# A change to a kernel

A Trainium2 kernel in raw Bass. Each change is traced through the code before it is run; then its result is given, and at the end why.

## The inputs

From the reference program:

~~~python
kernel_name = 'mk_xattn_ffn_d1_seqx_r8_1ece05'
~~~

The reference program's inputs, by name, type and shape:

~~~text
x: float32 [16, 256, 128]
ctx_768: float32 [16, 64, 96]
L0_xattn_Wq: float32 [128, 128]
L0_xattn_bq: float32 [128]
L0_xattn_Wk: float32 [96, 128]
L0_xattn_bk: float32 [128]
L0_xattn_Wv: float32 [96, 128]
L0_xattn_bv: float32 [128]
L0_xattn_Wo: float32 [128, 128]
L0_xattn_bo: float32 [128]
L0_ffn_gate_w: float32 [64, 128]
L0_ffn_gate_bias: float32 [64]
L0_ffn_eg_w: float32 [64, 64, 128]
L0_ffn_eu_w: float32 [64, 64, 128]
L0_ffn_ed_w: float32 [64, 128, 64]
L0_ffn_sg_w: float32 [128, 128]
L0_ffn_su_w: float32 [128, 128]
L0_ffn_sd_w: float32 [128, 128]
~~~

## The kernel

This version passes the check below. Parts that the changes do not touch are left out, as marked.

~~~python
from contextlib import ExitStack
import numpy as np
import concourse.bass as bass
from concourse import mybir
F32 = mybir.dt.float32
BF16 = mybir.dt.bfloat16
I32 = mybir.dt.int32
U32 = mybir.dt.uint32
ALU = mybir.AluOpType
ACT = mybir.ActivationFunctionType
AX = mybir.AxisListType
P = 128
B = 16
TPB = 2
TOK = TPB * P
KV = 64
D = 128
DC = 96
NH = 16
DH = D // NH
HP = NH // 2
VW = 32
RG = 4
HR = NH // RG
CHUNK = 2 * TOK
E = 64
INTER = 64
G = 8
TOPK = 6
KHALF = TOPK // 2
QUAD = 4
SLOTS = 4
YS_SLOTS = 2
U = P // 2
MOST_OPENED = TOK // U
HALVES = P // U
PAGES = (E + B * TOK * TOPK // U) // HALVES
NQ = PAGES // QUAD
CODE, EXPERT = D, D + 1
PC = D + 2
FILL = B * TOK * TOPK // P // B
FIRST_FILL = PAGES % FILL
FILLS = PAGES // FILL
FILLS_AHEAD = 1 + (E // HALVES - FIRST_FILL) // FILL + 1
FIRST_SUM = E // HALVES // QUAD + 2 * FILL // QUAD + 3
FIRST_LOAD = FIRST_SUM + 2
FIRST_STORE = FIRST_SUM + 6
NO_CODE = 1000000
STRAIGHT = 2
SHARED_EARLY = 10
SCALE = 1.0 / float(np.sqrt(DH))
EPS = 1e-5
BIG = 3.0e38
TAKEN = -1.0e38
ROUTE_STEPS = 18
PLACE_STEPS = 31
VBUFS = 3
X_PIECES = ((0, 1), (1, 2), (2, 4), (4, 8), (8, 12), (12, 16))
CTX_PIECES = ((0, 1), (1, 2), (2, 6), (6, 16))
UPFRONT = 5
MADE = 13
POWER_AFTER = {}
def build(nc, x, ctx_cols, wq, bq, wk, bk, wv, bv, wo, bo, gate_cols, gate_bias, expert_gu, expert_d, shared_gu, shared_d, out, pages, results):
    with ExitStack() as ctx:
        def sb(name, shape, dt=F32):
            return ctx.enter_context(nc.sbuf_tensor(name, shape, dt))
        def ps(name, cols):
            return ctx.enter_context(nc.psum_tensor(name, [P, cols], F32))
        def sem(name):
            return ctx.enter_context(nc.semaphore(name))
        bank_s = ps("bank_s", RG * CHUNK)
        bank_q = ps("bank_q", 512)
        bank_o = ps("bank_o", 512)
        bank_r = ps("bank_r", 512)
        bank_w = ps("bank_w", 512)
        chunk = [bank_s[:, c * CHUNK:(c + 1) * CHUNK] for c in range(RG)]
        xt_ps = [bank_s[:, i * 512:(i + 1) * 512] for i in range(2)]
        gu_ps = [bank_s[:, i * 512:(i + 1) * 512] for i in range(2, 4)]
        w_gu = sb("w_gu", [P, E, 2 * INTER])
        w_d = sb("w_d", [HALVES * INTER, E, D])
        sgu_t = sb("sgu_t", [D, 2 * P])
        sg_t, su_t = sgu_t[:, 0:P], sgu_t[:, P:2 * P]
        sd_t = sb("sd_t", [P, D])
        x_all = sb("x_all", [P, B * TOK])
        xb = sb("xb", [P, B * TPB, D])
        ident = sb("ident", [P, P])
        before = sb("before", [P, P])
# ... lines 88 to 178 left out
        sh_act = [sb(f"sh_act{i}", [P, TOK]) for i in range(2)]
        sh_h = [sb(f"sh_h{i}", [P, TOK]) for i in range(2)]
        ys = [flat[:, 0:TPB * TOPK * D].rearrange("p (t k h) -> p t k h", t=TPB, k=TOPK)
              for flat in (p_t[:, :, :].rearrange("p c n -> p (c n)"), empty[:, :, :].rearrange("p r c -> p (r c)"))]
# ... lines 183 to 202 left out
        payload_x, place_ready, code_ready, digits_done, packed = sem("payload_x"), sem("place_ready"), sem("code_ready"), sem("digits_done"), sem("packed")
        scattered = [[sem(f"scattered{i}_{t}") for t in range(TPB)] for i in range(2)]
        page_in = [sem(f"page_in{j}") for j in range(SLOTS)]
        y_out = [sem(f"y_out{j}") for j in range(SLOTS)]
        pxt_done, pxt_ready, gu_done, act_ready, h_ready = sem("pxt_done"), sem("pxt_ready"), sem("gu_done"), sem("act_ready"), sem("h_ready")
        y_done, y_ready, h_zeroed = sem("y_done"), sem("y_ready"), sem("h_zeroed")
        gu_lower, gu_upper, d_lower, d_upper = sem("gu_lower"), sem("gu_upper"), sem("d_lower"), sem("d_upper")
        sh_in, sh_silu, sh_ready, sh_done, sh_added = sem("sh_in"), sem("sh_silu"), sem("sh_ready"), sem("sh_done"), sem("sh_added")
        sh_bank, sh_out = (bank_r, bank_w), (bank_q, bank_o)
        ys_in, ys_last = [sem(f"ys_in{j}") for j in range(YS_SLOTS)], sem("ys_last")
# ... lines 213 to 218 left out
        def line(ap):
            return ap.rearrange("(a n) -> a n", a=1)
        def col(ap):
            return ap.rearrange("(p a) -> p a", a=1)
        def quads_before(b):
            return min((E // HALVES + FILL * (b + 1)) // QUAD, NQ)
        def on(n):
            return 0 <= n < B
        def norms(b):
            return slice(0 if on(b + 3) else TPB, 2 * TPB if on(b - 2) else TPB)
        def any_norm(b):
            return on(b + 3) or on(b - 2)
        FIRST_BODY, BODIES_END = -3, B + 3
        def filling(b):
            return 1 <= b <= 2
        block = ctx.enter_context(nc.Block())
        @block.sync
        def _(sp):
            def load_x(i):
                part = slice(TPB * X_PIECES[i][0], TPB * X_PIECES[i][1])
                sp.dma_start(xb[:, part, :], x_v[:, part, :]).then_inc(x_in[i], 16)
            def load_ctx(i):
                part = slice(CTX_PIECES[i][0], CTX_PIECES[i][1])
                sp.dma_start(ctx_t[:, part, :], ctx_cols[:, part, :]).then_inc(ctx_in[i], 16)
            def load_experts(w):
                part = slice(4 * w, 4 * w + 4)
                sp.dma_start(w_gu[:, part, :], expert_gu[:, part, :]).then_inc(experts_in, 16)
                for h in range(HALVES):
                    sp.dma_start(w_d[h * INTER:(h + 1) * INTER, part, :], expert_d[:, part, :]).then_inc(experts_in, 16)
            def prefill(k):
                sp.wait_ge(prefilled, 16 * (k + 1))
                sp.dma_start(fill_v[bass.ds(k, 1), :, :].rearrange("k p c -> (k p) c"),
                             empty[:, :, :].rearrange("p r c -> p (r c)")).then_inc(prefilled, 16)
# ... lines 252 to 269 left out
            sp.dma_start(sgu_t[:, :], shared_gu).then_inc(shared_in, 16)
            sp.dma_start(sd_t[:, :], shared_d).then_inc(shared_in, 16)
            for w in range(B):
                sp.wait_ge(xn2_ready, TPB * (w + 1))
# ... lines 274 to 276 left out
            for i in range(2):
                for t in range(TPB):
                    sp.wait_ge(scattered[i][t], 16 * TOPK * B // 2)
            def load_results(b):
                landed = quads_before(b)
                for j in range(SLOTS):
                    sp.wait_ge(y_out[j], 16 * QUAD * ((landed - j + SLOTS - 1) // SLOTS))
                if b >= YS_SLOTS:
                    sp.wait_ge(summed, TPB * (b - YS_SLOTS + 1))
                tiles = slice(b * TPB, (b + 1) * TPB)
                if b < B - 1:
                    sp.dma_start(ys[b % YS_SLOTS], ys_v[:, tiles, :, :]).then_inc(ys_in[b % YS_SLOTS], 16)
                else:
                    sp.dma_start(ys[b % YS_SLOTS][:, :, 0:KHALF, :], ys_v[:, tiles, 0:KHALF, :]).then_inc(ys_in[b % YS_SLOTS], 16)
                    sp.dma_start(ys[b % YS_SLOTS][:, :, KHALF:, :], ys_v[:, tiles, KHALF:, :]).then_inc(ys_last, 16)
            def store_tile(n):
                sp.wait_ge(summed, n + 1)
                sp.dma_start(out_v[:, n:n + 1, :], xb[:, n:n + 1, :]).then_inc(out_done, 16)
            def store(b):
                sp.wait_ge(summed, TPB * (b + 1))
                sp.dma_start(out_v[:, b * TPB:(b + 1) * TPB, :], xb[:, b * TPB:(b + 1) * TPB, :]).then_inc(out_done, 16)
# ... lines 298 to 320 left out
        def _(pool):
# ... lines 322 to 350 left out
            def inverse_deviations(b):
                part = norms(b)
                pool.wait_ge(ve_done, b + 4)
                if b >= FIRST_BODY + 2:
                    if on(b + 3):
                        pool.wait_ge(xn_ready, TPB * (b + 2))
                    if b >= 4:
                        pool.wait_ge(xn2_ready, TPB * (b - 3))
                pool.tensor_tensor(rstd[b % 2][:, part], ve[:, part], minus_half[:, part], ALU.pow).then_inc(rstd_done, 1)
            def wait_payload(n, t):
                pool.wait_ge(place_ready, TPB * n + t + 1)
                pool.wait_ge(payload_x, TPB * n + t + 1)
                pool.wait_ge(prefilled, 16 * (n + FILLS_AHEAD))
            def scatter(n, t, first, after):
                wait_payload(n, t)
                for k in range(first, after):
                    pool.indirect_dma_start(out=pages[:, :], out_offset=bass.IndirectOffsetOnAxis(
                        ap=place_i[n % 2][t][:, k:k + 1], axis=0), in_=payload[n % 2][:, t, k, :],
                        in_offset=None).then_inc(scattered[n % 2][t], 16)
            def body(b):
                n = b - 3
# ... lines 372 to 385 left out
            def quads(i):
                for j in range(SLOTS):
                    q = i * SLOTS + j
                    pool.wait_ge(code_ready, q + 1)
                    pool.wait_ge(y_ready, q + 1)
                    for g in range(QUAD):
                        pool.indirect_dma_start(out=results[:, :], out_offset=bass.IndirectOffsetOnAxis(
                            ap=codes[q % (2 * SLOTS)][:, g:g + 1], axis=0), in_=y_s[j][:, g, :],
                            in_offset=None).then_inc(y_out[j], 16)
# ... lines 395 to 397 left out
        def _(act):
# ... lines 399 to 406 left out
            def copy(dst, src):
                return act.activation(dst, src, ACT.Copy)
            def transposed_x(n):
                act.wait_ge(xt_done, n + 1)
                copy(xn_t[:, :], bank_q[:, 0:TOK]).then_inc(xts_ready, 1)
            def evacuate_qk(n):
                act.wait_ge(qkv_done, n + 1)
                act.activation(q_t[n % 2][:, :], bank_q[:, 0:TOK], ACT.Identity, bias=bqs_s[:, 0:1], scale=SCALE).then_inc(q_ready, 1)
                for i in range(HR):
                    act.activation(k_exp[n % 2][:, i * KV:(i + 1) * KV], bank_q[:, TOK:TOK + KV], ACT.Identity,
                                   bias=bkm_s[:, i:i + 1], scale=mask_r[:, i:i + 1]).then_inc(kexp_ready, 1)
            def transposed_x2(n):
                act.wait_ge(x2t_done, n + 1)
                copy(x_all[:, n * TOK:(n + 1) * TOK], bank_r[:, 0:TOK]).then_inc(x2t_ready, 1)
            def transposed_max(b):
                act.wait_ge(mxt_done, b + 1)
                copy(minus_max_t[:, :], bank_s[:, RG * CHUNK - TOK:]).then_inc(mxt_ready, 1)
            def exps(b):
                if b > 0:
                    act.wait_ge(pv_done, b)
                for c in range(RG):
                    act.wait_ge(chunk_done, RG * b + c + 1)
                    act.activation(p_t[:, c, :], chunk[c], ACT.Exp).then_inc(p_ready, 1)
            def copy_raw(b):
                act.wait_ge(pv_done, b + 1)
                copy(o_raw[:, :, :].rearrange("p s q -> p (s q)"), bank_o[:, :]).then_inc(raw_ready, 1)
            def transposed_o(b):
                act.wait_ge(ot_done, b + 1)
                copy(o_t[:, :], bank_o[:, 0:TOK]).then_inc(ot_ready, 1)
            def half_tanh(n):
                act.wait_ge(logit_done, n + 1)
                act.activation(sig[:, :, :].rearrange("p t e -> p (t e)"), bank_r[:, TOK:TOK + TPB * E], ACT.Tanh,
                               scale=0.5).then_inc(sig_ready, 1)
            def evacuate_v(n):
                if n >= VBUFS:
                    act.wait_ge(pv_done, n - VBUFS + 1)
                for h in range(2):
                    rows = slice(h * KV, (h + 1) * KV)
                    copy(v_s[n % VBUFS][rows, :, h * (DH + 1):h * (DH + 1) + DH],
                         bank_q[rows, TOK + KV:TOK + KV + D].rearrange("p (a h d) -> p a h d", h=2, d=DH)[
                             :, :, h, :]).then_inc(vblk_ready, 1)
            def normalise(n, tile, dst, side, at, done):
                act.wait_ge(nmr_done, at + 4)
                for t in range(TPB):
                    c = tile + t
                    act.activation(dst[:, t, :], xb[:, TPB * n + t, :], ACT.Identity, bias=nmr[side][:, c:c + 1],
                                   scale=rstd[side][:, c:c + 1]).then_inc(done, 1)
            def normalise_x(n, side):
                normalise(n, 0, xn, side, n - 3, xn_ready)
            def normalise_x2(n, side):
                if n >= 2:
                    act.wait_ge(payload_x, TPB * (n - 1))
                normalise(n, TPB, xn2[side], side, n + 2, xn2_ready)
            def copy_ranks(n):
                act.wait_ge(ranks_done, n + 1)
                act.wait_ge(placed, PLACE_STEPS * n)
                copy(ranks[:, :, :].rearrange("p a e -> p (a e)"), bank_r[:, 0:(TPB + 1) * E]).then_inc(ranks_ready, 1)
            def fill_payload(n, side, t):
                act.wait_ge(xn2_ready, TPB * n + t + 1)
                act.wait_ge(scattered[n % 2][t], 16 * TOPK * (n // 2))
                copy(payload[n % 2][:, t, :, 0:D], xn2[side][:, t, :].unsqueeze(1).to_broadcast([P, TOPK, D])).then_inc(payload_x, 1)
            def body(b):
                side = b % 2
                if filling(b):
# ... lines 471 to 483 left out
                    evacuate_qk(b + 2)
                else:
                    if on(b + 2):
                        transposed_x(b + 2)
# ... lines 488 to 518 left out
            def page_x(q):
                act.wait_ge(pxt_done, q + 1)
                copy(pxt[q % 2][:, :], xt_ps[q % 2]).then_inc(pxt_ready, 1)
            def page_result(q):
                j = q % SLOTS
                act.wait_ge(y_done, q + 1)
                if q >= SLOTS:
                    act.wait_ge(y_out[j], 16 * QUAD * (q // SLOTS))
                copy(y_s[j][:, :, :], y_ps[q % 2][:, :].rearrange("p (g h) -> p g h", g=QUAD)).then_inc(y_ready, 1)
            upper_experts = {}
            def fetch_gu_upper(q):
                act.wait_ge(packed, q + 1)
                v = nc.values_load(expert_i[q % SLOTS][U:U + 1, 0:1], engines=(mybir.EngineType.Activation,), min_val=0,
                                   max_val=E ** QUAD - 1,
                                   skip_runtime_bounds_check_because="it packs four results of max_index over E experts")
                upper_experts[q] = [(v // E ** g) % E for g in range(QUAD)]
                if q >= 2:
                    act.wait_ge(gu_done, q - 1)
                for g, e in enumerate(upper_experts[q]):
                    copied = copy(gu_now[q % 2][:, g, 1, :], w_gu[:, bass.ds(e, 1), :].rearrange("p e i -> p (e i)"))
                copied.then_inc(gu_upper, 1)
            def fetch_d_upper(q):
                if q >= 3:
                    act.wait_ge(y_done, q - 2)
                for g, e in enumerate(upper_experts.pop(q)):
                    copied = copy(d_now[q % 3][INTER:2 * INTER, g, :],
                                  w_d[INTER:2 * INTER, bass.ds(e, 1), :].rearrange("p e h -> p (e h)"))
                copied.then_inc(d_upper, 1)
            def quad(q):
                act.wait_ge(gu_done, q + 1)
                if q > 0:
                    act.wait_ge(h_ready, HALVES * q)
                act.activation(s_act[:, :, :, :].rearrange("p g h t -> p (g h t)"), gu_ps[q % 2][0:INTER, :], ACT.Silu).then_inc(act_ready, 1)
                if q + 1 < NQ:
                    page_x(q + 1)
                if q < STRAIGHT:
                    fetch_d_upper(q + 1)
                    page_result(q)
                    fetch_gu_upper(q + 2)
                    if q == STRAIGHT - 1:
                        fetch_d_upper(q + 2)
                else:
                    if q > STRAIGHT:
                        page_result(q - 1)
                    if q + 2 < NQ:
                        fetch_gu_upper(q + 2)
                        fetch_d_upper(q + 2)
            def shared(b):
                act.wait_ge(sh_in, b + 1)
                if b >= 2:
                    act.wait_ge(sh_ready, b - 1)
                act.activation(sh_act[b % 2][:, :], sh_bank[b % 2][:, 0:TOK], ACT.Silu).then_inc(sh_silu, 1)
            for b in range(B):
                shared(b)
            act.wait_ge(experts_in, 48 * B)
            page_x(0)
            fetch_gu_upper(0)
            fetch_d_upper(0)
            fetch_gu_upper(1)
            for q in range(NQ):
                quad(q)
            page_result(NQ - 1)
        @block.vector
        def _(dve):
            dve.memset(empty[:, :, :], 0.0).then_inc(empty_zeroed, 1)
            dve.wait_ge(empty_zeroed, 1)
            dve.memset(empty[:, :, CODE:CODE + 1].bitcast(I32), NO_CODE).then_inc(empty_ready, 1)
            dve.wait_ge(made, MADE)
            dve.memset(fill[:, :], 0.0)
            dve.memset(ones_h[:, :], 1.0)
            for g in range(QUAD):
                dve.memset(digit[:, g:g + 1], float(E ** g))
            for j in range(2):
                dve.memset(h_t[j][:, :, :, :], 0.0).then_inc(h_zeroed, 1)
            dve.memset(minus_max[:, :, :], 0.0)
            for r in range(RG):
                rows = slice(r * VW, (r + 1) * VW)
                dve.tensor_copy(pick[rows, :, :], ident[rows, r * VW:r * VW + HR].unsqueeze(2).to_broadcast([VW, HR, KV]))
            dve.tensor_reduce(mask_r[:, :], head_mask[:, :].rearrange("p (r i) -> p i r", r=RG), AX.X, ALU.add)
            dve.memset(next_page[1][:, :], float(E)).then_inc(dve_made, 1)
            def x_tile(i):
                return xb[:, bass.ds(i, 1), :].rearrange("p t h -> p (t h)")
            def stats(n, t, st, st_done):
                dve.bn_stats(st[:, t, :], x_tile(TPB * n + t)).then_inc(st_done, 1)
            def aggregate(st, mv, mv_done):
                for t in range(TPB):
                    dve.bn_aggr(mv[:, t, :], st[:, t, :]).then_inc(mv_done, 1)
            def maxima(b, j):
                dve.tensor_reduce(minus_max[:, j, :].rearrange("p (r i) -> p r i", r=RG)[:, :, 0:HR],
                                  bank_s[:, :].rearrange("p (r t i k) -> p r t i k", r=RG, t=TPB, k=KV)[:, :, j, :, :], AX.X,
                                  ALU.max, negate=True).then_inc(mx_done, 1)
            def routing(n, fillers):
                at = {}
                def chained(name, ins):
                    at[name] = len(at) + 1
                    ins.then_inc(route, 1)
                def after(name):
                    dve.wait_ge(route, n * ROUTE_STEPS + at[name])
                def filler():
                    if fillers:
                        fillers.pop(0)()
                dve.wait_ge(sig_ready, n + 1)
                chained("score", dve.scalar_tensor_tensor(out=score[:, :, :], in0=sig[:, :, :], scalar=0.5,
                                                          in1=gb_half[:, :].unsqueeze(1).to_broadcast([P, TPB, E]),
                                                          op0=ALU.mult, op1=ALU.add))
                after("score")
                chained("groups", dve.tensor_reduce(grp[:, :, 0:G], score[:, :, :].rearrange("p t (g e) -> p t g e", g=G),
# ... lines 626 to 646 left out
                after(("top", 1))
                chained("sum", dve.tensor_reduce(wsum[:, :], top[:, :, 8 - TOPK:8], AX.X, ALU.add))
                for t in range(TPB):
                    chained(("chosen", t), dve.match_replace(msk_rep[:, t, :], top[:, t, :], msk[:, t, :], -BIG))
                    chained(("index", t), dve.max_index(top_at[:, t, :], top[:, t, :], msk[:, t, :]))
                after("sum")
                chained("divisor", dve.tensor_scalar(wsum[:, :], wsum[:, :], 1e-8, None, ALU.add))
                after(("chosen", 1))
                dve.tensor_scalar(chosen[:, :, :], msk_rep[:, :, 0:E], TAKEN, None, ALU.is_lt).then_inc(chosen_ready, 1)
# ... lines 656 to 662 left out
            def place_step(n, name, ins):
                places_at.setdefault(name, len(places_at) + 1)
                ins.then_inc(placed, 1)
            def after_place_step(n, name):
                dve.wait_ge(placed, PLACE_STEPS * n + places_at[name])
            def find_rows(n):
# ... lines 669 to 673 left out
                if n > 0:
                    dve.wait_ge(placed, PLACE_STEPS * n)
                chained("filled_to", dve.tensor_tensor(filled_to[:, :], ranks[:, TPB, :], fill[:, :], ALU.add))
                chained("rank", dve.tensor_tensor(rank[:, :, :], ranks[:, 0:TPB, :], both(fill), ALU.add))
                for t in range(TPB):
                    dve.wait_ge(scattered[n % 2][t], 16 * TOPK * (n // 2))
                chained("expert", dve.tensor_copy(pay[:, :, :, EXPERT].bitcast(U32), top_at[:, :, 8 - TOPK:8]))
                after("filled_to")
# ... lines 682 to 684 left out
                chained("row_here", dve.scalar_tensor_tensor(out=row[:, :, :], in0=rank[:, :, :], scalar=-float(U),
                                                             in1=both(base2), op0=ALU.add, op1=ALU.add))
                after("full")
                more = full
                for m in range(2, MOST_OPENED + 1):
                    chained(("opens", m), dve.scalar_tensor_tensor(out=opens[:, :], in0=filled_to[:, :], scalar=float(m * U),
                                                                   in1=more[:, :], op0=ALU.is_gt, op1=ALU.add))
                    more = opens
                    after(("opens", m))
                chained("pages", dve.tensor_tensor_scan(next_page[n % 2][:, :], opens[:, :], zeros[:, :],
                                                        next_page[1 - n % 2][:, E - 1:E], ALU.add, ALU.add))
                chained("fill", dve.scalar_tensor_tensor(out=fill[:, :], in0=opens[:, :], scalar=-float(U),
                                                         in1=filled_to[:, :], op0=ALU.mult, op1=ALU.add))
                after("pages")
                chained("first", dve.tensor_tensor(first[:, :], next_page[n % 2][:, :], opens[:, :], ALU.subtract))
                code = pay[:, :, :, CODE].bitcast(I32)
                chained("code", dve.tensor_scalar(code, code, 2 * TOK * TOPK, None, ALU.add))
                after("first")
                chained("jump", dve.scalar_tensor_tensor(out=jump[:, :], in0=first[:, :], scalar=float(U),
                                                         in1=base2[:, :], op0=ALU.mult, op1=ALU.subtract))
                chained("on", dve.scalar_tensor_tensor(out=base2[:, :], in0=opens[:, :], scalar=float(U), in1=base2[:, :],
                                                       op0=ALU.mult, op1=ALU.add))
                after("jump")
                chained("jumped", dve.scalar_tensor_tensor(out=jumped[:, :, :], in0=rank[:, :, :], scalar=float(U),
                                                           in1=both(jump), op0=ALU.is_ge, op1=ALU.mult))
                chained("move", dve.tensor_tensor(move[:, :], jump[:, :], full[:, :], ALU.mult))
                after("jumped")
                chained("row", dve.tensor_tensor(row[:, :, :], row[:, :, :], jumped[:, :, :], ALU.add))
                after("move")
                chained("base2", dve.tensor_tensor(base2[:, :], base2[:, :], move[:, :], ALU.add))
            def pick_rows(n, t):
                if t == 0:
                    after_place_step(n, "row")
                for k in range(TOPK):
                    place_step(n, ("pick", t, k), dve.scalar_tensor_tensor(
                        out=picked[:, k, :], in0=iota_e[:, :], scalar=expert_f[:, t, k:k + 1], in1=row[:, t, :],
                        op0=ALU.is_equal, op1=ALU.mult, accum_out=place[:, t, k:k + 1]))
                assert t == 0 or len(places_at) == PLACE_STEPS
            def places_to_int(n, t):
                after_place_step(n, ("pick", t, TOPK - 1))
                dve.tensor_copy(place_i[n % 2][t][:, :], place[:, t, :]).then_inc(place_ready, 1)
            pv = bank_o[:, :].rearrange("p (a e) -> p a e", e=VW)[:, :, 0:2 * (DH + 1)].rearrange("p a (v e) -> p a v e", e=DH + 1)
            def sum_inverse(b):
                dve.wait_ge(back_done, b + 1)
                dve.reciprocal(rsum[:, :].rearrange("p (a v) -> p a v", v=2), pv[:, :, :, DH]).then_inc(rsum_done, 1)
            def divide_by_sum(b):
                dve.wait_ge(rsum_done, b + 1)
                dve.tensor_tensor(o_s[:, :, :].rearrange("p (a v) d -> p a v d", v=2), pv[:, :, :, 0:DH],
                                  rsum[:, :].rearrange("p (a v) -> p a v", v=2).unsqueeze(3).to_broadcast([P, TPB * HP, 2, DH]),
                                  ALU.mult).then_inc(o_ready, 1)
            def add_attention(b):
                dve.wait_ge(wo_done, b + 1)
                xt = xb[:, bass.ds(TPB * b, TPB), :]
                dve.tensor_tensor(xt, bank_o[:, TOK:2 * TOK].rearrange("p (t h) -> p t h", h=D), xt, ALU.add).then_inc(x2_done, 1)
            def residual_stats(n):
                for t in range(TPB):
                    stats(n, t, st2, st2_done)
            def first_stats(n, t):
                for i, (start, after) in enumerate(X_PIECES):
                    if n == start and t == 0:
                        dve.wait_ge(x_in[i], 16)
                if t == 0 and n > 0:
                    dve.wait_ge(mv1_done, TPB * n)
                stats(n, t, st1, st1_done)
            def deviations(b):
                part = norms(b)
                if on(b + 3):
                    dve.wait_ge(mv1_done, TPB * (b + 4))
                if on(b - 2):
                    dve.wait_ge(mv2_done, TPB * (b - 1))
                if b > FIRST_BODY:
                    dve.wait_ge(rstd_done, b + 3)
                dve.tensor_scalar(ve[:, part], mv[:, part, 1], EPS, None, ALU.add).then_inc(ve_done, 1)
            def shifts(b):
                part = norms(b)
                dve.wait_ge(rstd_done, b + 4)
                dve.scalar_tensor_tensor(out=nmr[b % 2][:, part], in0=mv[:, part, 0], scalar=-1.0, in1=rstd[b % 2][:, part],
                                         op0=ALU.mult, op1=ALU.mult).then_inc(nmr_done, 1)
            def both_maxima(b):
                dve.wait_ge(scores_done, b + 1)
                for j in range(TPB):
                    maxima(b, j)
            def places_first(b):
                shifts(b)
                if on(b - 3):
                    find_rows(b - 3)
                    for t in range(TPB):
                        pick_rows(b - 3, t)
                        places_to_int(b - 3, t)
                both_maxima(b)
                sum_inverse(b - 1)
                divide_by_sum(b - 1)
# ... lines 777 to 792 left out
            def body(b):
                nothing = lambda: None
                if filling(b):
                    places_first(b)
                    fillers = [nothing]
                else:
                    maxima_first(b)
                    fillers = [(lambda: places_to_int(b - 3, 1)) if on(b - 3) else nothing]
                if on(b + 4):
                    fillers += [nothing, lambda: first_stats(b + 4, 0), nothing, lambda: first_stats(b + 4, 1)]
# ... lines 803 to 835 left out
            dve.wait_ge(out_in, 48)
            dve.tensor_scalar(bv_rep[:, :], wo_s[:, :], 0.0, bv_s[:, 0:1], ALU.mult, ALU.add).then_inc(bvrep_ready, 1)
            body(FIRST_BODY + 2)
            dve.wait_ge(bias_done, 1)
            dve.tensor_tensor(bias_s[:, :, :], bank_o[:, 0:TPB * D].rearrange("p (t h) -> p t h", h=D),
                              bo_s[:, :].unsqueeze(1).to_broadcast([P, TPB, D]), ALU.add).then_inc(bias_ready, 1)
            dve.wait_ge(gate_in, 32)
            dve.tensor_scalar(gb_half[:, :], gb_s[:, :], 0.5, None, ALU.add)
            for b in range(FIRST_BODY + 3, BODIES_END):
                body(b)
            def pack_experts(q):
                j = q % SLOTS
                dve.wait_ge(page_in[j], 16 * (q // SLOTS + 1))
                if q > 0:
                    dve.wait_ge(packed, q)
                if q >= SLOTS:
                    dve.wait_ge(gu_upper, q - SLOTS + 1)
                dve.tensor_tensor(digits[:, :], pg[j][:, :, EXPERT].bitcast(I32), digit[:, :], ALU.mult).then_inc(digits_done, 1)
                dve.wait_ge(digits_done, q + 1)
                with nc.allow_low_precision(reason="whole numbers below 2 ** 24 are exact in float32"):
                    dve.tensor_reduce(expert_i[j][:, :], digits[:, :], AX.X, ALU.add).then_inc(packed, 1)
            lower_experts = {}
            def fetch_gu_lower(q):
                dve.wait_ge(packed, q + 1)
                v = nc.values_load(expert_i[q % SLOTS][0:1, 0:1], engines=(mybir.EngineType.DVE,), min_val=0,
                                   max_val=E ** QUAD - 1,
                                   skip_runtime_bounds_check_because="it packs four results of max_index over E experts")
                lower_experts[q] = [(v // E ** g) % E for g in range(QUAD)]
                if q >= 2:
                    dve.wait_ge(gu_done, q - 1)
                for g, e in enumerate(lower_experts[q]):
                    copied = dve.tensor_copy(gu_now[q % 2][:, g, 0, :], w_gu[:, bass.ds(e, 1), :].rearrange("p e i -> p (e i)"))
                copied.then_inc(gu_lower, 1)
            def fetch_d_lower(q):
                if q >= 3:
                    dve.wait_ge(y_done, q - 2)
                for g, e in enumerate(lower_experts.pop(q)):
                    copied = dve.tensor_copy(d_now[q % 3][0:INTER, g, :],
                                             w_d[0:INTER, bass.ds(e, 1), :].rearrange("p e h -> p (e h)"))
                copied.then_inc(d_lower, 1)
            def combine(b, t):
                n = TPB * b + t
                dve.wait_ge(ys_in[b % YS_SLOTS], 16 * (b // YS_SLOTS + 1))
                dve.wait_ge(sh_added, b + 1)
                xt = xb[:, n, :]
                for k in range(TOPK):
                    if k > 0:
                        dve.wait_ge(added, (TOPK - 1) * n + k)
                    part = dve.scalar_tensor_tensor(out=xt, in0=ys[b % YS_SLOTS][:, t, k, :], scalar=weight[:, n, k:k + 1], in1=xt,
                                                    op0=ALU.mult, op1=ALU.add)
                    part.then_inc(added if k < TOPK - 1 else summed, 1)
            def combine_last():
                b = B - 1
                base = (TOPK - 1) * TPB * b
                count, mine = 0, [0] * TPB
                for half in range(2):
                    if half == 0:
                        dve.wait_ge(ys_in[b % YS_SLOTS], 16 * (b // YS_SLOTS + 1))
                    else:
                        dve.wait_ge(ys_last, 16)
                    for t in range(TPB):
                        n = TPB * b + t
                        xt = xb[:, n, :]
                        for k in range(half * KHALF, (half + 1) * KHALF):
                            if k > 0:
                                dve.wait_ge(added, base + mine[t])
                            part = dve.scalar_tensor_tensor(out=xt, in0=ys[b % YS_SLOTS][:, t, k, :], scalar=weight[:, n, k:k + 1], in1=xt,
                                                            op0=ALU.mult, op1=ALU.add)
                            if k < TOPK - 1:
                                count += 1
                                mine[t] = count
                                part.then_inc(added, 1)
                            else:
                                part.then_inc(summed, 1)
            def combine_next(q):
                b, t = divmod(q - FIRST_SUM, 3)
                if b >= 0 and t < TPB:
                    combine(b, t)
            def take_codes(q):
                j = q % SLOTS
                if q >= 2 * SLOTS:
                    dve.wait_ge(y_out[j], 16 * QUAD * (q // SLOTS - 1))
                dve.scalar_tensor_tensor(out=codes[q % (2 * SLOTS)][:, :], in0=spare[:, :], scalar=float(q * QUAD * P),
                                         in1=pg[j][:, :, CODE].bitcast(I32), op0=ALU.add, op1=ALU.min).then_inc(code_ready, 1)
            def quad(q):
                if STRAIGHT <= q < NQ - 2:
                    pack_experts(q + 2)
                if q >= STRAIGHT:
                    take_codes(q)
                dve.wait_ge(act_ready, q + 1)
                if q >= 2:
                    dve.wait_ge(y_done, q - 1)
                for h in range(HALVES):
                    dve.tensor_tensor(h_t[q % 2][h * INTER:(h + 1) * INTER, :, h, :],
                                      gu_ps[q % 2][INTER:2 * INTER, :].rearrange("p (g h t) -> p g h t", g=QUAD, h=HALVES)[:, :, h, :],
                                      s_act[:, :, h, :], ALU.mult).then_inc(h_ready, 1)
                if q < STRAIGHT:
                    take_codes(q)
                    fetch_d_lower(q + 1)
                    pack_experts(q + 2)
                    fetch_gu_lower(q + 2)
                    if q == STRAIGHT - 1:
                        fetch_d_lower(q + 2)
                elif q + 2 < NQ:
                    fetch_gu_lower(q + 2)
                    fetch_d_lower(q + 2)
                combine_next(q)
            def shared_product(b):
                dve.wait_ge(sh_silu, b + 1)
                if b >= 2:
                    dve.wait_ge(sh_done, b - 1)
                dve.tensor_tensor(sh_h[b % 2][:, :], sh_bank[b % 2][:, TOK:2 * TOK], sh_act[b % 2][:, :],
                                  ALU.mult).then_inc(sh_ready, 1)
            def shared_sum(b):
                dve.wait_ge(sh_done, b + 1)
                xt = xb[:, bass.ds(TPB * b, TPB), :]
                dve.tensor_tensor(xt, sh_out[b % 2][:, 0:TOK].rearrange("p (t h) -> p t h", h=D), xt, ALU.add).then_inc(sh_added, 1)
            for b in range(B):
                shared_product(b)
                if b > 0:
                    shared_sum(b - 1)
            shared_sum(B - 1)
            dve.wait_ge(route, ROUTE_STEPS * B)
            dve.wait_ge(experts_in, 48 * B)
            pack_experts(0)
            fetch_gu_lower(0)
            fetch_d_lower(0)
            pack_experts(1)
            fetch_gu_lower(1)
            for q in range(NQ):
                quad(q)
            for n in range(NQ - FIRST_SUM, 3 * (B - 1)):
                combine_next(FIRST_SUM + n)
            combine_last()
        @block.tensor
        def _(pe):
            def transposes(outs, ins, done):
                for o, i in zip(outs, ins):
                    k = i.shape[0]
                    last = pe.transpose(o, i, ident[0:k, 0:k])
                last.then_inc(done, 1)
            def mm(dst, w, v):
                return pe.matmul(dst, w, v, start=True, stop=True)
            def transpose_x(n):
                pe.wait_ge(xn_ready, TPB * (n + 1))
                if n > 0:
                    pe.wait_ge(q_ready, n)
                    pe.wait_ge(kexp_ready, HR * n)
                    pe.wait_ge(vblk_ready, 2 * n)
                transposes([bank_q[:, t * P:(t + 1) * P] for t in range(TPB)], [xn[:, t, :] for t in range(TPB)], xt_done)
            def project(n):
                pe.wait_ge(xts_ready, n + 1)
                if n == 0:
                    pe.wait_ge(proj_in, 48)
                for i, (start, after) in enumerate(CTX_PIECES):
                    if n == start:
                        pe.wait_ge(ctx_in[i], 16)
                mm(bank_q[:, 0:TOK], wq_s[:, :], xn_t[:, :])
                mm(bank_q[:, TOK:TOK + KV], wk_s[:, :], ctx_t[:, n, 0:KV])
                mm(bank_q[:, TOK + KV:TOK + KV + D], ctx_t[:, n, :], wv_s[:, :]).then_inc(qkv_done, 1)
            def transpose_x2(n):
                side = n % 2
                pe.wait_ge(xn2_ready, TPB * (n + 1))
                pe.wait_ge(ranks_ready, n)
                transposes([bank_r[:, t * P:(t + 1) * P] for t in range(TPB)], [xn2[side][:, t, :] for t in range(TPB)], x2t_done)
            def logits(n):
                pe.wait_ge(x2t_ready, n + 1)
                if n == 0:
                    pe.wait_ge(gate_in, 32)
                for t in range(TPB):
                    last = mm(bank_r[:, TOK + t * E:TOK + (t + 1) * E], x_all[:, n * TOK + t * P:n * TOK + (t + 1) * P], gw_t[:, :])
                last.then_inc(logit_done, 1)
            def count_choosers(n):
                pe.wait_ge(chosen_ready, n + 1)
                mm(bank_r[:, 0:E], before_h[:, :], chosen[:, 0, :])
                pe.matmul(bank_r[:, E:2 * E], before_h[:, :], chosen[:, 1, :], start=True, stop=False)
                pe.matmul(bank_r[:, E:2 * E], ones_h[:, :], chosen[:, 0, :], start=False, stop=True)
                pe.matmul(bank_r[:, 2 * E:3 * E], ones_h[:, :], chosen[:, 0, :], start=True, stop=False)
                pe.matmul(bank_r[:, 2 * E:3 * E], ones_h[:, :], chosen[:, 1, :], start=False, stop=True).then_inc(ranks_done, 1)
            def scores(b):
                pe.wait_ge(q_ready, b + 1)
                pe.wait_ge(kexp_ready, HR * (b + 1))
                if b > 0:
                    pe.wait_ge(p_ready, RG * b)
                for j in range(TPB):
                    for r in range(RG):
                        rows = slice(r * VW, (r + 1) * VW)
                        last = mm(chunk[r][:, j * TOK:(j + 1) * TOK], q_t[b % 2][rows, j * P:(j + 1) * P], k_exp[b % 2][rows, :])
                last.then_inc(scores_done, 1)
            def transpose_max(b):
                pe.wait_ge(mx_done, TPB * (b + 1))
                transposes([bank_s[:, RG * CHUNK - TOK + t * P:RG * CHUNK - TOK + (t + 1) * P] for t in range(TPB)],
                           [minus_max[:, t, :] for t in range(TPB)], mxt_done)
            def products(b, c, u):
                rows = slice(c * VW, (c + 1) * VW)
                pe.matmul(chunk[c][:, u * TOK:(u + 1) * TOK], k_exp[b % 2][rows, u * P:(u + 1) * P], q_t[b % 2][rows, :],
                          start=True, stop=False)
            def less_max(c, u):
                rows = slice(c * VW, (c + 1) * VW)
                return pe.matmul(chunk[c][:, u * TOK:(u + 1) * TOK], pick[rows, 2 * u:2 * u + 2, :].rearrange("p v k -> p (v k)"),
                                 minus_max_t[rows, :], start=False, stop=True)
            def first_products(b):
                for c in range(RG - 1):
                    products(b, c, 0)
            def shifted_scores(b):
                pe.wait_ge(mxt_ready, b + 1)
                products(b, RG - 1, 0)
                for c in range(RG):
                    less_max(c, 0)
                for c in range(RG):
                    products(b, c, 1)
                for c in range(RG):
                    less_max(c, 1).then_inc(chunk_done, 1)
            def values(b):
                pe.wait_ge(p_ready, RG * (b + 1))
                pe.wait_ge(vblk_ready, 2 * (b + 1))
                if b == 0:
                    pe.wait_ge(bias_ready, 1)
                else:
                    pe.wait_ge(x2_done, b)
                for a in range(HP):
                    j, half = a % RG, a // RG
                    last = mm(bank_o[j * VW:(j + 1) * VW, half * TOK:(half + 1) * TOK], v_s[b % VBUFS][:, a, :],
                              p_t[:, a // 2, (a % 2) * TOK:(a % 2 + 1) * TOK])
                last.then_inc(pv_done, 1)
            def transpose_back(b):
                pe.wait_ge(raw_ready, b + 1)
                transposes([bank_o[:, i * P:(i + 1) * P] for i in range(2 * TPB)],
                           [o_raw[:, i % 2, (i // 2) * P:(i // 2 + 1) * P] for i in range(2 * TPB)], back_done)
            def transpose_o(b):
                pe.wait_ge(o_ready, b + 1)
                o_flat = o_s[:, :, :].rearrange("p h d -> p (h d)")
                transposes([bank_o[:, t * P:(t + 1) * P] for t in range(TPB)],
                           [o_flat[:, t * P:(t + 1) * P] for t in range(TPB)], ot_done)
            def out_projection(b):
                pe.wait_ge(ot_ready, b + 1)
                pe.matmul(bank_o[:, TOK:TOK + TPB * D], ident[:, :], bias_s[:, :, :].rearrange("p t h -> p (t h)"),
                          start=True, stop=False)
                for t in range(TPB):
                    last = pe.matmul(bank_o[:, TOK + t * D:TOK + (t + 1) * D], o_t[:, t * P:(t + 1) * P], wo_s[:, :],
                                     start=False, stop=t == TPB - 1)
                last.then_inc(wo_done, 1)
# ... lines 1078 to 1125 left out
            for t in range(TPB):
                last = mm(bank_o[:, t * D:(t + 1) * D], bv_rep[:, :], wo_s[:, :])
            last.then_inc(bias_done, 1)
            pe.wait_ge(dve_made, 2)
            for b in range(FIRST_BODY + 2, BODIES_END):
                body(b)
            def page_x(q):
                j = q % SLOTS
                pe.wait_ge(page_in[j], 16 * (q // SLOTS + 1))
                transposes([xt_ps[q % 2][:, g * P:(g + 1) * P] for g in range(QUAD)], [pg[j][:, g, 0:D] for g in range(QUAD)],
                           pxt_done)
            def gate_up(q):
                pe.wait_ge(pxt_ready, q + 1)
                pe.wait_ge(gu_lower, q + 1)
                pe.wait_ge(gu_upper, q + 1)
                for u in range(HALVES * QUAD):
                    g, h = divmod(u, HALVES)
                    last = mm(gu_ps[q % 2][:, u * U:(u + 1) * U], gu_now[q % 2][:, g, h, :], pxt[q % 2][:, u * U:(u + 1) * U])
                last.then_inc(gu_done, 1)
            def down(q):
                pe.wait_ge(h_ready, HALVES * (q + 1))
                pe.wait_ge(d_lower, q + 1)
                pe.wait_ge(d_upper, q + 1)
                if q >= 2:
                    pe.wait_ge(y_ready, q - 1)
                for g in range(QUAD):
                    last = mm(y_ps[q % 2][:, g * D:(g + 1) * D], h_t[q % 2][:, g, :, :].rearrange("p h t -> p (h t)"), d_now[q % 3][:, g, :])
                last.then_inc(y_done, 1)
            def shared_gate_up(b):
                cols = slice(b * TOK, (b + 1) * TOK)
                if b >= 2:
                    pe.wait_ge(sh_ready, b - 1)
                mm(sh_bank[b % 2][:, 0:TOK], sg_t[:, :], x_all[:, cols])
                mm(sh_bank[b % 2][:, TOK:2 * TOK], su_t[:, :], x_all[:, cols]).then_inc(sh_in, 1)
            def shared_down(b):
                pe.wait_ge(sh_ready, b + 1)
                if b >= 2:
                    pe.wait_ge(sh_added, b - 1)
                for t in range(TPB):
                    end = mm(sh_out[b % 2][:, t * D:(t + 1) * D], sh_h[b % 2][:, t * P:(t + 1) * P], sd_t[:, :])
                end.then_inc(sh_done, 1)
            pe.wait_ge(p_ready, RG * B)
            pe.wait_ge(x2_done, B)
            pe.wait_ge(ranks_ready, B)
            pe.wait_ge(shared_in, 32)
            pe.wait_ge(vblk_ready, 2 * B)
            shared_gate_up(0)
            for b in range(1, B):
                if b == SHARED_EARLY:
                    pe.wait_ge(scattered[1][0], 16 * TOPK * B // 2)
                shared_gate_up(b)
                shared_down(b - 1)
            shared_down(B - 1)
            page_x(0)
            pe.wait_ge(sh_added, B)
            pe.wait_ge(h_zeroed, 2)
            for q in range(NQ):
                gate_up(q)
                if q + 1 < NQ:
                    page_x(q + 1)
                if q < STRAIGHT:
                    down(q)
                elif q > STRAIGHT:
                    down(q - 1)
            down(NQ - 1)
INPUTS = ["x", "ctx_768", "L0_xattn_Wq", "L0_xattn_bq", "L0_xattn_Wk", "L0_xattn_bk", "L0_xattn_Wv", "L0_xattn_bv",
          "L0_xattn_Wo", "L0_xattn_bo", "L0_ffn_gate_w", "L0_ffn_gate_bias", "L0_ffn_eg_w", "L0_ffn_eu_w",
          "L0_ffn_ed_w", "L0_ffn_sg_w", "L0_ffn_su_w", "L0_ffn_sd_w"]
def kernel(**inputs):
    import concourse.bacc as bacc
    from concourse.bass_utils import run_bass_kernel_spmd
    nc = bacc.Bacc("TRN2", target_bir_lowering=False, num_devices=1)
    w = {name.replace("L0_xattn_", "").replace("L0_ffn_", ""): np.asarray(inputs[name]) for name in INPUTS}
    ctx_cols = w["ctx_768"].transpose(2, 0, 1)
    layouts = {
        "x": w["x"], "ctx_cols": np.concatenate([ctx_cols, ctx_cols], axis=2),
        "wq": w["Wq"], "bq": w["bq"], "wk": w["Wk"], "bk": w["bk"], "wv": w["Wv"], "bv": w["bv"], "wo": w["Wo"], "bo": w["bo"],
        "gate_cols": w["gate_w"].T, "gate_bias": w["gate_bias"],
        "expert_gu": np.concatenate([w["eg_w"], w["eu_w"]], axis=1).transpose(2, 0, 1),
        "expert_d": w["ed_w"].transpose(2, 0, 1),
        "shared_gu": np.concatenate([w["sg_w"], w["su_w"]], axis=0).T, "shared_d": w["sd_w"].T}
    arrays, args = {}, []
    for name, a in layouts.items():
        a = np.ascontiguousarray(a)
        arrays[f"in_{name}"] = a
        args.append(nc.dram_tensor(f"in_{name}", a.shape, mybir.dt.from_np(a.dtype), kind="ExternalInput").ap())
    args.append(nc.dram_tensor("out_x", (B, TOK, D), F32, kind="ExternalOutput").ap())
    args.append(nc.dram_tensor("pages", (PAGES * P, PC), F32, kind="Internal").ap())
    args.append(nc.dram_tensor("results", (B * TOK * TOPK + PAGES * P, D), F32, kind="Internal").ap())
    build(nc, *args)
    return run_bass_kernel_spmd(nc, [arrays], core_ids=[0]).results[0]["out_x"]
~~~

## The check

Each version is built for the chip and then run in the instruction-level simulator with its race detector on. The run must end, and the outputs must be finite and agree with the reference within bounds. A version can fail by a data race, a semaphore race, a deadlock, NaN or inf, wrong values, a read of memory that it has not written, or a refusal by the build. The simulator fills memory that was never written with NaN and refuses most reads of bytes that still belong to an earlier tile.

## Change 1, to the kernel above

~~~diff
--- before.py
+++ after.py
@@ -48,6 +48,7 @@
 NO_CODE = 1000000
 STRAIGHT = 2
 SHARED_EARLY = 10
+SHARED_LATE = B - 2
 SCALE = 1.0 / float(np.sqrt(DH))
 EPS = 1e-5
 BIG = 3.0e38
@@ -568,13 +569,15 @@
                 if b >= 2:
                     act.wait_ge(sh_ready, b - 1)
                 act.activation(sh_act[b % 2][:, :], sh_bank[b % 2][:, 0:TOK], ACT.Silu).then_inc(sh_silu, 1)
-            for b in range(B):
+            for b in range(SHARED_LATE):
                 shared(b)
             act.wait_ge(experts_in, 48 * B)
             page_x(0)
             fetch_gu_upper(0)
             fetch_d_upper(0)
             fetch_gu_upper(1)
+            for b in range(SHARED_LATE, B):
+                shared(b)
             for q in range(NQ):
                 quad(q)
             page_result(NQ - 1)
@@ -936,6 +939,8 @@
                     fetch_gu_lower(q + 2)
                     if q == STRAIGHT - 1:
                         fetch_d_lower(q + 2)
+                        for b in range(SHARED_LATE, B):
+                            shared_sum(b)
                 elif q + 2 < NQ:
                     fetch_gu_lower(q + 2)
                     fetch_d_lower(q + 2)
@@ -948,13 +953,14 @@
                                   ALU.mult).then_inc(sh_ready, 1)
             def shared_sum(b):
                 dve.wait_ge(sh_done, b + 1)
+                out_bank = (sh_out if b < SHARED_LATE else sh_bank)[b % 2]
                 xt = xb[:, bass.ds(TPB * b, TPB), :]
-                dve.tensor_tensor(xt, sh_out[b % 2][:, 0:TOK].rearrange("p (t h) -> p t h", h=D), xt, ALU.add).then_inc(sh_added, 1)
-            for b in range(B):
+                dve.tensor_tensor(xt, out_bank[:, 0:TOK].rearrange("p (t h) -> p t h", h=D), xt, ALU.add).then_inc(sh_added, 1)
+            for b in range(SHARED_LATE):
                 shared_product(b)
                 if b > 0:
                     shared_sum(b - 1)
-            shared_sum(B - 1)
+            shared_sum(SHARED_LATE - 1)
             dve.wait_ge(route, ROUTE_STEPS * B)
             dve.wait_ge(experts_in, 48 * B)
             pack_experts(0)
@@ -962,6 +968,8 @@
             fetch_d_lower(0)
             pack_experts(1)
             fetch_gu_lower(1)
+            for b in range(SHARED_LATE, B):
+                shared_product(b)
             for q in range(NQ):
                 quad(q)
             for n in range(NQ - FIRST_SUM, 3 * (B - 1)):
@@ -1159,10 +1167,11 @@
                 mm(sh_bank[b % 2][:, TOK:2 * TOK], su_t[:, :], x_all[:, cols]).then_inc(sh_in, 1)
             def shared_down(b):
                 pe.wait_ge(sh_ready, b + 1)
-                if b >= 2:
+                if 2 <= b < SHARED_LATE:
                     pe.wait_ge(sh_added, b - 1)
-                for t in range(TPB):
-                    end = mm(sh_out[b % 2][:, t * D:(t + 1) * D], sh_h[b % 2][:, t * P:(t + 1) * P], sd_t[:, :])
+                out_bank = (sh_out if b < SHARED_LATE else sh_bank)[b % 2]
+                for t in range(TPB):
+                    end = mm(out_bank[:, t * D:(t + 1) * D], sh_h[b % 2][:, t * P:(t + 1) * P], sd_t[:, :])
                 end.then_inc(sh_done, 1)
             pe.wait_ge(p_ready, RG * B)
             pe.wait_ge(x2_done, B)
@@ -1170,19 +1179,24 @@
             pe.wait_ge(shared_in, 32)
             pe.wait_ge(vblk_ready, 2 * B)
             shared_gate_up(0)
-            for b in range(1, B):
+            for b in range(1, SHARED_LATE):
                 if b == SHARED_EARLY:
-                    pe.wait_ge(scattered[1][0], 16 * TOPK * B // 2)
+                    pe.wait_ge(scattered[1][1], 16 * (TOPK * (B // 2 - 1) + 2))
                 shared_gate_up(b)
                 shared_down(b - 1)
-            shared_down(B - 1)
+            shared_down(SHARED_LATE - 1)
             page_x(0)
-            pe.wait_ge(sh_added, B)
+            for b in range(SHARED_LATE, B):
+                shared_gate_up(b)
+            pe.wait_ge(sh_added, SHARED_LATE)
             pe.wait_ge(h_zeroed, 2)
             for q in range(NQ):
                 gate_up(q)
                 if q + 1 < NQ:
                     page_x(q + 1)
+                if q == 1:
+                    for b in range(SHARED_LATE, B):
+                        shared_down(b)
                 if q < STRAIGHT:
                     down(q)
                 elif q > STRAIGHT:
~~~

### Trace

**1. The hunks.**
- Constants: `SHARED_LATE = B - 2` is 14.
- ACT: `shared(0..13)` stays in place. `shared(14)` and `shared(15)` move behind `fetch_gu_upper(1)`. They touch `sh_act`, bank_r, bank_w, `sh_in`, `sh_ready`, `sh_silu`.
- DVE quad: at q = 1, after `fetch_d_lower(3)`, come `shared_sum(14)` and `shared_sum(15)`.
- `shared_sum`: the late results are read from `sh_bank` (14 in bank_r, 15 in bank_w) instead of `sh_out`.
- DVE loop: products 0..13 and sums 0..13 come first; products 14 and 15 follow `fetch_gu_lower(1)`.
- PE `shared_down`: the late ones write `sh_bank` columns 0:256 and drop the `sh_added` wait.
- PE loop: the pacing wait becomes `scattered[1][1]` at `16 * (TOPK * (B // 2 - 1) + 2)`. `shared_gate_up(14, 15)` follow `page_x(0)`, the wait on `sh_added` becomes 14, and the late `shared_down` calls sit at q = 1.

The bodies of `body` and the lines that define `y_ps` and `gu_now` are left out.

**2. ACT, late `shared`.** `shared(14)` waits `sh_in >= 15` and `sh_ready >= 13`; `shared(15)` waits 16 and 14. PE issues gate_up 14 and 15 after `page_x(0)`, each needing `sh_ready` 13 and 14, which products 12 and 13 supply in the early loop. `sh_act[0]` was last read by product 12, and `sh_ready >= 13` covers that. Closed.

**3. Can the start of the page phase hang?** PE goes through `shared_down(13)`, `page_x(0)`, gate_up 14 and 15, then `sh_added >= 14`, which DVE reaches with `shared_sum(13)`. ACT then needs `pxt_done` 1 and `packed` 1 and 2. DVE supplies both `pack_experts` before products 14 and 15, and `pack_experts(1)` waits only for `page_in[1]`. Products wait `sh_silu` 15 and 16, which ACT posts after `fetch_gu_upper(1)`. At q = 0, PE `gate_up(0)` has `pxt_ready` 1, `gu_lower` 1 and `gu_upper` 1, all earlier on their engines. No cycle.

**4. Does q = 1 hang?** PE runs `gate_up(1)`, `page_x(2)`, shared_down 14 and 15, `down(1)`. The shared_downs need `sh_ready` 15 and 16, posted before DVE's quad(0). `down(1)` needs `h_ready` 4, which DVE posts before it reaches the sums. DVE then does `fetch_gu_lower(3)` (`gu_done` 2) and `fetch_d_lower(3)` (`y_done` 1), then waits `sh_done` 15 and 16. PE needs nothing from DVE that follows the sums. Closed without a cycle.

**5. Are bank_r and bank_w safe for the late outputs?** `shared_down(14)` overwrites the gate columns of bank_r. Silu 14 has finished because product 14 waits `sh_silu >= 15`, and PE waits `sh_ready >= 15` for product 14. The same holds in bank_w with 16. `start=True` sets the clear of written bits, which the Trainium skill's PSUM page says spans the bank; each of the two tiles fills its own columns and accumulates nothing, so the second clear costs nothing. `shared_sum` reads after `sh_done`. A collision with `y_ps` would need `y_ps` to lie in bank_r or bank_w; its line is left out, so no fault is claimed there.

**6. Banks of the early outputs.** Sums 12 and 13 read bank_q and bank_o. PE waits `sh_added >= 14` before the first `down`, so these reads have finished. The dropped wait in the late `shared_down` guarded `sh_out`, which these no longer write. Closed.

**7. `sh_h`.** Product 14 overwrites `sh_h[0]` after `sh_done >= 13`, that is shared_down 12; product 15 after 14. Closed by `dve.wait_ge(sh_done, b - 1)`.

**8. Is `shared_sum(15)` ordered before `combine_last`?** No printed wait reaches `sh_added` 16 now: `combine(14)` asks for 15, and `combine_last` asks for none. `combine_last` does wait on `ys_in[1]`, whose load on SP waited `summed >= 28`. Those increments come from DVE instructions issued after the sums on a strict FIFO that starts and finishes in order, so the sums had completed. The `sh_added` wait of `combine(14)` covers its own tiles. Closed by `sp.wait_ge(summed, TPB * (b - YS_SLOTS + 1))`.

**9. The pacing wait.** Old value: `16 * 6 * 8` = 768 on `scattered[1][0]`, the total of all eight odd bodies. New value: `16 * (6 * 7 + 2)` = 704 on `scattered[1][1]`. Seven odd bodies give 672; n = 15 adds six DMAs of 16 each, ending at 768. So 704 lies inside the last group. Is the count certain to name the first two of the six?

`scatter` issues `for k in range(first, after)` indirect DMAs from `pool`, each `.then_inc(scattered[n % 2][t], 16)`, with no wait between them in its loop. The Trainium skill's DMA page says that nothing orders DMAs across the 16 engines, and that when DMAs in flight share a semaphore, an intermediate threshold can be filled by a later DMA's engine completions. So 32 increments above 672 can come from k = 0 and 1, or partly from k = 2 to 5. Different increments can meet this wait. Whether `body` puts waits between two calls of `scatter` is left out; none is visible inside it.

**10. Do other waits have this shape?** `fill_payload` asks for `16 * TOPK * (n // 2)`, with the next group issued only after `payload_x`, so all earlier DMAs have landed. `prefill` waits for its predecessor. `take_codes` at q = 8 asks for 64, and quad 4's stores wait through `y_ready` for `page_result(4)`, which itself waited for 64. `x_in`, `ctx_in` and `ys_last` have a semaphore of their own per piece. Every printed DMA wait is at a group's end; 704 is the exception.

**11. Does any data hang on 704?** `shared_gate_up(10)` reads `x_all` and `sgu_t`, ordered by `ranks_ready` and `shared_in`. The wait only paces PE, so values would come out right. The check names the semaphore race itself, though, and it needs no damaged byte. SP still waits for the full 768 before the later phase. No hang either: the scatters of n = 15 do not depend on PE's shared loop.

**12. Weighing.** The riskiest moved accesses, the late outputs into bank_r and bank_w, close on `sh_ready` and `sh_done`. No deadlock or wrong value follows from the printed lines. The mid-group wait at 704 is met by whichever increments of six unordered DMAs arrive first, on every schedule where they are in flight together. The forecast is a semaphore race on `scattered[1][1]`. The remaining doubt is whether the detector treats DMAs of one Pool queue as ordered.

Verdict before the run: it fails with a semaphore race (chance of passing: 24 in 100).

### Result

The version failed with a semaphore race.

~~~text
SemaphoreRace: PE (I-14916) waits for semaphore $174 scattered1_1 >= 704, which can be met by Pool (I-1216) (incremented it to 688), Pool (I-1219) (incremented it to 704) and also by Pool (I-1228) (incremented it to 752), Pool (I-1231) (incremented it to 768): on hardware the wait may pass after either.
~~~

## Trying a fix

Step 9 found this: PE (I-14916) can reach 704 through Pool (I-1216, 688; I-1219, 704), while I-1228 (752) and I-1231 (768) can also supply increments. The pacing wait must count the whole last group, 768, keeping the change's semaphore.

~~~diff
--- before.py
+++ after.py
@@ -1182,5 +1182,5 @@
             for b in range(1, SHARED_LATE):
                 if b == SHARED_EARLY:
-                    pe.wait_ge(scattered[1][1], 16 * (TOPK * (B // 2 - 1) + 2))
+                    pe.wait_ge(scattered[1][1], 16 * TOPK * B // 2)
                 shared_gate_up(b)
                 shared_down(b - 1)
~~~

The threshold becomes 16 * 6 * 8 = 768, the total for scattered[1][1], so no increment remains uncounted. Its scatters need nothing from the paced PE loop, and SP already waits for this total, so a new deadlock is unlikely. The remaining risk is a second fault in the moved shared work: y_ps sharing bank_r or bank_w, or sum 15 reaching combine_last through summed. The printed lines favour a pass. Chance of passing: 88 in 100.

The patched version passed the check.

The run confirms that the full total on `scattered[1][1]` clears the race and uncovers no second fault in the check; the patched version was not run on a chip. The patch cures the fault and gives up the release inside the last group. "must count the whole last group" is too strong: 672 would also do, since `fill_payload` waits for it before `payload_x` lets the scatters of n = 15 start.

## Why change 1 failed

The deciding rule comes from the Trainium skill's DMA page: nothing orders DMAs across the 16 engines, and later completions can fill an intermediate count. Before the change, PE waited for the full total of `scattered[1][0]`, beyond which no increment exists.

On a chip the wait may really pass early, but on the printed lines it only paces PE: `x_all` is ordered by `ranks_ready`, `sgu_t` by `shared_in`. Wrong results are not expected there (not run).

The trace in hindsight. Step 9 decided it, and its numbers recount correctly. Step 3 is false in "`pack_experts(1)` waits only for `page_in[1]`": it also waits `packed >= 1` and `digits_done >= 2`, both supplied earlier by DVE itself, so its conclusion of no cycle stands.

The result settles step 12's doubt: the detector does not treat these Pool DMAs as ordered. Step 5 rested on the left-out line of `y_ps`, and step 9 left `body` open; the patched version keeps the late bank_r and bank_w use, so the simulator found no fault there.

To carry over. When a wait is put at a count inside a group of DMAs that share one semaphore, check whether later members of the group can supply the same count. They can unless they are ordered after the wait or after the increments that it counts; a wait for the semaphore's full total is free of that.
